# A change to a kernel

A Trainium2 kernel in raw Bass. Each change is traced through the code before it is run; then its result is given, and at the end why.

## The reference

~~~python
import numpy as np
import jax
import jax.numpy as jnp
def _softmax(x, axis=-1):
    return jax.nn.softmax(x, axis=axis)
def _gelu(x):
    return jax.nn.gelu(x, approximate=True)
def _silu(x):
    return jax.nn.silu(x)
def _sigmoid(x):
    return jax.nn.sigmoid(x)
def _layernorm(x, axis=-1, eps=1e-05):
    m = jnp.mean(x, axis=axis, keepdims=True)
    v = jnp.var(x, axis=axis, keepdims=True)
    return (x - m) / jnp.sqrt(v + eps)
def _scatter_add(tgt, idx, src, axis=0):
    return tgt.at[idx].add(src)
def _segment_sum(src, seg, n):
    return jax.ops.segment_sum(src, seg, n)
kernel_name = 'mk_gnn_resnorm_d2_gnn_r32_40d893'
def setup_inputs(seed: int=0):
    np.random.seed(seed)
    _w = jnp.asarray
    def _rec_inputs():
        import jax
        import jax.numpy as jnp
        _gk = jax.random.key(seed)
        x = -0.0003713 + 1 * jax.random.normal(jax.random.fold_in(_gk, 1), (3125, 128), jnp.float32)
        src = jax.random.randint(jax.random.fold_in(_gk, 2), (100000,), 0, 3125, jnp.int32)
        dst = jnp.minimum((3125 * jax.random.uniform(jax.random.fold_in(_gk, 3), (100000,)) ** 2.0).astype(jnp.int32), 99999)
        _o = jnp.argsort(dst, stable=True)
        src = src[_o]
        dst = dst[_o]
        edge_attr_64 = -5.16925e-05 + 1.00005 * jax.random.normal(jax.random.fold_in(_gk, 11), (100000, 64), jnp.float32)
        edge_type_8 = jax.random.randint(jax.random.fold_in(_gk, 13), (100000,), 0, 8, jnp.int32)
        return (x, src, dst, edge_attr_64, edge_type_8)
    x, src, dst, edge_attr_64, edge_type_8 = _rec_inputs()
    def _L0_gnn_setup():
        import jax, jax.numpy as jnp
        import numpy as np
        N_NODES = 3125
        N_EDGES = 50000
        IN_CH = 128
        OUT_CH = 128
        EDGE_DIM = 64
        key = jax.random.key(seed)
        ks = jax.random.split(key, 7)
        x = jax.random.normal(ks[0], (N_NODES, IN_CH), dtype=jnp.float32)
        edge_index = jax.random.randint(ks[1], (2, N_EDGES), 0, N_NODES, dtype=jnp.int64)
        edge_attr = jax.random.normal(ks[2], (N_EDGES, EDGE_DIM), dtype=jnp.float32)
        lim1 = 1.0 / np.sqrt(IN_CH)
        W_lin = jax.random.uniform(ks[3], (IN_CH, OUT_CH), minval=-lim1, maxval=lim1, dtype=jnp.float32)
        b_lin = jax.random.uniform(ks[4], (OUT_CH,), minval=-lim1, maxval=lim1, dtype=jnp.float32)
        lim2 = 1.0 / np.sqrt(EDGE_DIM)
        W_edge = jax.random.uniform(ks[5], (EDGE_DIM, OUT_CH), minval=-lim2, maxval=lim2, dtype=jnp.float32)
        b_edge = jax.random.uniform(ks[6], (OUT_CH,), minval=-lim2, maxval=lim2, dtype=jnp.float32)
        return {'x': x, 'edge_index': edge_index, 'edge_attr': edge_attr, 'W_lin': W_lin, 'b_lin': b_lin, 'W_edge': W_edge, 'b_edge': b_edge}
    _L0_gnn_all = _L0_gnn_setup()
    _L0_gnn_in = {k: v for k, v in _L0_gnn_all.items() if k in ('W_lin', 'b_lin', 'W_edge', 'b_edge')}
    del _L0_gnn_all
    def _L1_gnn_setup():
        import jax, jax.numpy as jnp
        import numpy as np
        N = 3125
        E = 18750
        R = 8
        F = 128
        H = 128
        def rgcn_conv(x, src, dst, etype, W, root, bias):
            n, r = (x.shape[0], W.shape[0])
            msg = x[src]
            seg = dst * r + etype
            sums = jax.ops.segment_sum(msg, seg, num_segments=n * r)
            cnt = jax.ops.segment_sum(jnp.ones((src.shape[0],), dtype=x.dtype), seg, num_segments=n * r)
            h = (sums / jnp.maximum(cnt, 1.0)[:, None]).reshape(n, r, -1)
            return jnp.einsum('nrf,rfo->no', h, W) + x @ root + bias
        key = jax.random.key(seed)
        ks = jax.random.split(key, 12)
        s = 0.05
        x = jax.random.normal(ks[0], (N, F), dtype=jnp.float32)
        edge_index = jax.random.randint(ks[1], (2, E), 0, N, dtype=jnp.int64)
        edge_type = jnp.sort(jax.random.randint(ks[2], (E,), 0, R, dtype=jnp.int64))
        return {'x': x, 'edge_index': edge_index, 'edge_type': edge_type, 'W1': jax.random.normal(ks[3], (R, F, H), dtype=jnp.float32) * s, 'root1': jax.random.normal(ks[4], (F, H), dtype=jnp.float32) * s, 'b1': jax.random.normal(ks[5], (H,), dtype=jnp.float32) * s, 'W2': jax.random.normal(ks[6], (R, H, H), dtype=jnp.float32) * s, 'root2': jax.random.normal(ks[7], (H, H), dtype=jnp.float32) * s, 'b2': jax.random.normal(ks[8], (H,), dtype=jnp.float32) * s, 'W3': jax.random.normal(ks[9], (R, H, H), dtype=jnp.float32) * s, 'root3': jax.random.normal(ks[10], (H, H), dtype=jnp.float32) * s, 'b3': jax.random.normal(ks[11], (H,), dtype=jnp.float32) * s}
    _L1_gnn_all = _L1_gnn_setup()
    _L1_gnn_in = {k: v for k, v in _L1_gnn_all.items() if k in ('W1', 'root1', 'b1', 'W2', 'root2', 'b2', 'W3', 'root3', 'b3')}
    del _L1_gnn_all
    return {'x': x, 'src': src, 'dst': dst, 'edge_attr_64': edge_attr_64, 'edge_type_8': edge_type_8, 'L0_gnn_W_lin': _L0_gnn_in['W_lin'], 'L0_gnn_b_lin': _L0_gnn_in['b_lin'], 'L0_gnn_W_edge': _L0_gnn_in['W_edge'], 'L0_gnn_b_edge': _L0_gnn_in['b_edge'], 'L1_gnn_W1': _L1_gnn_in['W1'], 'L1_gnn_root1': _L1_gnn_in['root1'], 'L1_gnn_b1': _L1_gnn_in['b1'], 'L1_gnn_W2': _L1_gnn_in['W2'], 'L1_gnn_root2': _L1_gnn_in['root2'], 'L1_gnn_b2': _L1_gnn_in['b2'], 'L1_gnn_W3': _L1_gnn_in['W3'], 'L1_gnn_root3': _L1_gnn_in['root3'], 'L1_gnn_b3': _L1_gnn_in['b3']}
def reference(x, src, dst, edge_attr_64, edge_type_8, L0_gnn_W_lin, L0_gnn_b_lin, L0_gnn_W_edge, L0_gnn_b_edge, L1_gnn_W1, L1_gnn_root1, L1_gnn_b1, L1_gnn_W2, L1_gnn_root2, L1_gnn_b2, L1_gnn_W3, L1_gnn_root3, L1_gnn_b3):
    import jax
    import jax.numpy as jnp
    def _L0_gnn_ref(x, edge_index, edge_attr, W_lin, b_lin, W_edge, b_edge):
        import jax, jax.numpy as jnp
        import numpy as np
        N_NODES = 3125
        N_EDGES = 50000
        IN_CH = 128
        OUT_CH = 128
        EDGE_DIM = 64
        h = x @ W_lin + b_lin
        row, col = (edge_index[0], edge_index[1])
        x_j = h[col]
        msg = x_j + (edge_attr @ W_edge + b_edge)
        aggr = jax.ops.segment_sum(msg, row, num_segments=h.shape[0])
        return jax.nn.relu(aggr)
    def _L1_gnn_ref(x, edge_index, edge_type, W1, root1, b1, W2, root2, b2, W3, root3, b3):
        import jax, jax.numpy as jnp
        import numpy as np
        N = 3125
        E = 18750
        R = 8
        F = 128
        H = 128
        def rgcn_conv(x, src, dst, etype, W, root, bias):
            n, r = (x.shape[0], W.shape[0])
            msg = x[src]
            seg = dst * r + etype
            sums = jax.ops.segment_sum(msg, seg, num_segments=n * r)
            cnt = jax.ops.segment_sum(jnp.ones((src.shape[0],), dtype=x.dtype), seg, num_segments=n * r)
            h = (sums / jnp.maximum(cnt, 1.0)[:, None]).reshape(n, r, -1)
            return jnp.einsum('nrf,rfo->no', h, W) + x @ root + bias
        src, dst = (edge_index[0], edge_index[1])
        u = jax.nn.relu(rgcn_conv(x, src, dst, edge_type, W1, root1, b1))
        u = jax.nn.relu(rgcn_conv(u, src, dst, edge_type, W2, root2, b2))
        return rgcn_conv(u, src, dst, edge_type, W3, root3, b3)
    edge_index = jnp.stack([src, dst])
    x = _layernorm(x + _L0_gnn_ref(x, edge_index, edge_attr_64, L0_gnn_W_lin, L0_gnn_b_lin, L0_gnn_W_edge, L0_gnn_b_edge), axis=-1)
    x = _layernorm(x + _L1_gnn_ref(x, edge_index, edge_type_8, L1_gnn_W1, L1_gnn_root1, L1_gnn_b1, L1_gnn_W2, L1_gnn_root2, L1_gnn_b2, L1_gnn_W3, L1_gnn_root3, L1_gnn_b3), axis=-1)
    return x
_drawn_inputs = setup_inputs
def setup_inputs(seed=0):
    import zlib
    import numpy as np
    out = dict(_drawn_inputs(seed))
    spreads = {}
    factors = {}
    for name, (base, spread) in spreads.items():
        noise = np.random.default_rng([zlib.crc32(name.encode()), seed]).standard_normal(out[name].shape)
        drawn = base * np.exp(spread * noise) if base else spread * noise
        out[name] = jnp.asarray(drawn.astype(out[name].dtype))
    for name, factor in factors.items():
        out[name] = (out[name] * factor).astype(out[name].dtype)
    return out
~~~

## The kernel

This version passes the check below. Parts that the changes do not touch are left out, as marked.

~~~python
from contextlib import ExitStack
import concourse.bass as bass
from concourse import mybir
F32 = mybir.dt.float32
F16 = mybir.dt.float16
U8 = mybir.dt.uint8
BF16 = mybir.dt.bfloat16
I32 = mybir.dt.int32
ALU = mybir.AluOpType
ACT = mybir.ActivationFunctionType
AX = mybir.AxisListType
ET = mybir.EngineType
P = 128
D = 128
# ... lines 15 to 20 left out
def ds(start, size):
    return bass.ds(start, size)
def gnn_resnorm(nc, x, src, dst, edge_attr, edge_type, W_lin, b_lin, W_edge, b_edge, W1, root1, b1,
# ... lines 24 to 26 left out
    NW = -(-N // P)
# ... lines 28 to 37 left out
    SUM = D + EA1
# ... lines 39 to 46 left out
    assert TC % NB == 1 and EC % 2 == 0 and COLS % NB == 0 and NW % 2 == 1
    assert 0 < SPARE and SPARE % 2 == 0 and SPARE // 2 <= P // ZB
    assert FULL % CH == 0 and 0 < FULL
    assert FREE_WIN >= NW and COLS < 1 << CB and (E + P - 1) < 1 << 24
    BLK = 4
# ... lines 52 to 54 left out
    PADDED = E + CELLS * (BLK - 1)
    SUPER = P * BLK
    NS = (PADDED + NW * (SUPER - BLK)) // SUPER
    NS = -(-NS // 10) * 10
    HI = NS * BLK
# ... lines 60 to 65 stand in the diff
    KEYBITS = 13
    SORT_AT = 9400
    LOWEST = 71
    NOKEY = (1 << KEYBITS) - 1
    GC = 16
# ... lines 71 to 77 left out
    RB = 6
    assert Q == 100 and F == 50 and CELLS <= NOKEY and HI <= 1024 and TA % 3 == 0 and TA3 <= 512 and AG % 4 == 1
    assert COLS % GC == 0 and GROUPS % 2 == 1 and LEAD % 2 == 0 and EC % 2 == 0 and BUILDS % 2 == 0 and BUILDS < GROUPS
    assert NS == SPG * (TC // NB) and SPG % 4 == 2 and TA < 2048 and NS <= 512 and SPH * BLK * R * 3 <= 512
    ctx = ExitStack()
    with ctx:
        def sb(name, shape, dt=F32):
            return ctx.enter_context(nc.sbuf_tensor(name, shape, dt))
        def sem(name):
            return ctx.enter_context(nc.semaphore(name))
        slot_rows = nc.dram_tensor("slot_rows", [SLOTS + NW * P + COLS, PAY], F32).ap()
        slot_blocks = slot_rows.rearrange("(b r) f -> b (r f)", r=P // ZB)
        codes = nc.dram_tensor("codes", [-(-TA // P) * P, P], U8).ap()
        code_groups = codes[0:TA, :].rearrange("(g k) p -> g (k p)", k=BLK)
# ... lines 92 to 95 left out
        def words(tensor, start, size, dt=F32):
            return tensor[:, start:start + size] if dt == F32 else tensor[:, start:start + size].bitcast(dt)
        iota_h = sb("iota_h", [P, TA], F16)
# ... lines 99 to 102 left out
        before = sb("before", [P, P])
# ... lines 104 to 110 left out
        part_i = sb("part_i", [P, 1], I32)
# ... lines 112 to 116 left out
        tiles_i = sb("tiles_i", [P, NW], I32)
        base_i = sb("base_i", [P, NW], I32)
# ... lines 119 to 125 left out
        clear_idx = sb("clear_idx", [P, ZB], I32)
# ... lines 127 to 129 left out
        row_st = sb("row_st", [P, NB, CH], I32)
        idx_st = sb("idx_st", [P, NB, CH], I32)
        tile_bucket = sb("tile_bucket", [1, 3, TA3], I32)
        super_win = sb("super_win", [1, NS], I32)
        slot_lo = sb("slot_lo", [P, HI])
        slot_w = sb("slot_w", [P, HI])
        a_code = sb("a_code", [P, TA], F16)
        block_idx = sb("block_idx", [P, NS], I32)
# ... lines 138 to 148 left out
        in_win = words(y_sb, 0, HALF, F16)
        count_to = words(y_sb, HALF, HALF, F16)
        key_bits = words(y_sb, 0, COLS * KEYBITS // 2, F16).rearrange("p (c b) -> p c b", b=KEYBITS)
# ... lines 152 to 192 left out
        pick_t = words(y_sb, at, TA, F16).rearrange("p (b t) -> p b t", b=2)
        at += TA
        slot_i = words(y_sb, at, HI, I32)
        at += HI
        slot_j = words(y_sb, at, HI, I32)
        at += HI
        code = words(y_sb, at, HI // 2, F16)
        at += HI // 2
        slot_used = words(y_sb, at, HI)
        at += HI
        slot_lo2 = words(y_sb, at, HI // 2, F16)
        at += HI // 2
        sel_t = words(y_sb, at, SPH * R).rearrange("p (s r) -> p s r", r=R)
        at += SPH * R
        sel_tw = words(y_sb, at, SPH * BLK * R * 3)
        at += SPH * BLK * R * 3
        w_sum = words(y_sb, at, SPH * BLK)
        at += SPH * BLK
        win_st = words(y_sb, at, 2 * SUM).rearrange("p (b f) -> p b f", b=2)
        at += 2 * SUM
        hT = words(y_sb, at, NB * P).rearrange("p (b m) -> p b m", b=NB)
        at += NB * P
        assert at <= pairs_at - 2 * NS, at
        MID = 18816
        mid = sb("mid", [P, MID])
        at = 0
        def take(size, dt=F32):
            nonlocal at
            at += size
            assert at <= MID
            return words(mid, at - size, size, dt)
        raw = take(3 * COLS, I32).rearrange("p (a c) -> p a c", a=3)
        key, key2 = take(COLS, I32), take(COLS, I32)
        win_h = take(COLS // 2, F16)
        behind = take(COLS)
        row_of = take(COLS, I32)
# ... lines 229 to 233 left out
        pos_i, pos_a, pos_b, pos_c = (take(GC, I32) for _ in range(4))
# ... lines 235 to 253 left out
        cell_i = take(F, I32)[0:Q, :]
# ... lines 255 to 257 left out
        tw_i = take(1, I32)[0:Q, :]
        ta_col = take(4)[0:F, :]
        started_b = take(NS)[0:Q, :]
        started_a = take(TA, F16)[0:F, :].rearrange("p (b t) -> p b t", b=2)
# ... lines 262 to 265 left out
        block_i, block_a, block_n = take(NS, I32), take(NS, I32), take(NS, I32)
# ... lines 267 to 269 left out
        sums = take(NW * SUM)
        h = sums[:, 0:NW * D]
        nodes = take(NW * D)
        kept_hT = take(NW * P)
        w_rel = take(3 * (R + 1) * D).rearrange("p (l f) -> p l f", l=3)
        late = at
        a_pick = take(4 * BLK * P).rearrange("p (b m) -> p b m", b=4)
# ... lines 277 to 283 stand in the diff
        at = MID - TILES
        assert at >= max(late, sort_end)
        tile_win = take(TILES, I32)[0:1, :]
        ps = ctx.enter_context(nc.psum_tensor("ps", [P, 8, 512], F32))
        ps_flat = ps[:, :, :].rearrange("p a b -> p (a b)")
# ... lines 289 to 296 left out
        assert ACC == 7 and 2 * SUM <= 512 and CH == 8 and BLK == 4 and 4 * F1 <= 512
        names = ("tails_set iota_made zeros_made pool_const src_in dst_in type_in x_in w_in spare_cleared "
                 "to_clear_made last_cleared dve_step mask_made scan_made behind_made half_made rows_made "
                 "counts_ready offsets_ready term_made term_added start_turned started_made windows_made "
                 "meta_made staged bits_made hist_picked hist_used counted "
                 "rows_summed sums_made tiles_made starts_made cells_made edge_made a_started a_counted b_started "
                 "b_counted cell_picked cell_added diff_made prefix_made table_set masks_made "
                 "qf_picked d_picked turned_q bits_copied q_copied paired same_made looked_up "
# ... lines 305 to 311 stand in the diff
        S = {n: sem(n) for n in names.split()}
        ea_in_sem = [sem(f"ea_loaded{i}") for i in range(2)]
        scattered = [sem(f"scattered{i}") for i in range(NB)]
# ... lines 315 to 321 stand in the diff
        NCONST = 12
# ... lines 323 to 334 stand in the diff
            if not (isinstance(value, int) and value <= 0):
                eng.wait_ge(semaphore, value)
        def in_turns(eng, n, body, turns=2):
            for i in range(turns):
                body(i, i, 0)
            with eng.Fori(1, n // turns) as j:
                for b in range(turns):
                    body(turns * j + b, b, j)
            for i in range(n // turns * turns, n):
                body(i, i % turns, i // turns)
        def staggered(eng, n, stages):
            last = n + max(delay for _, delay in stages)
            begin, end = -(-(last - n + NB) // NB) * NB, n // NB * NB
            assert begin <= end and all(delay >= -1 for _, delay in stages) and n % NB == 1
# ... lines 349 to 370 left out
        def in_turns_led(eng, n, early, late, turns, lead):
            end = (n - lead) // turns
            for i in range(lead):
                early(i, i % turns, i // turns)
            for i in range(turns):
                early(i + lead, (i + lead) % turns, (i + lead) // turns)
                late(i, i, 0)
            with eng.Fori(1, end) as j:
                for b in range(turns):
                    early(turns * j + (b + lead), (b + lead) % turns, j + (b + lead) // turns)
                    late(turns * j + b, b, j)
            for i in range(end * turns, n):
                if i + lead < n:
                    early(i + lead, (i + lead) % turns, (i + lead) // turns)
                late(i, i % turns, i // turns)
# ... lines 386 to 395 left out
        def steps_of(i, b, n):
            if isinstance(i, int) and i == TC - 1:
# ... lines 398 to 401 left out
        def _(sp):
            def edges(k, v, done):
                for p0, p1, n in ((0, 112, COLS), (112, 127, COLS), (127, 128, FULL)):
                    sp.dma_start(raw[p0:p1, k, 0:n],
                                 v[p0 * COLS:(p1 - 1) * COLS + n].rearrange("(p c) -> p c", c=n)
                                 ).then_inc(done, 16)
            sp.wait_ge(S["tails_set"], 1)
# ... lines 409 to 413 left out
            def load_attr(i, par, parts):
                sp.wait_ge(S["staged"], 3 * i + 3)
                for p0, p1 in parts:
                    sp.dma_start(ea_in[p0:p1, par, :], attr_by_col[p0:p1, ds(i * CH * EA, CH * EA)]
# ... lines 418 to 420 left out
            sp.wait_ge(S["zeros_made"], 1)
            sp.dma_start(slot_rows[SLOTS - SPARE * P:SLOTS, :].rearrange("(p i) f -> p (i f)", p=P).rearrange(
                "p (i f) -> p i f", f=SPARE * PAY // 2),
                zeros[:, 0:SPARE * PAY // 2].unsqueeze(1).to_broadcast([P, 2, SPARE * PAY // 2])
                ).then_inc(S["spare_cleared"], 16)
            with sp.Fori(1, FULL // CH // 2) as j:
                for par in range(2):
                    load_attr(2 * j + par, par, ((0, P),))
            with sp.Fori(FULL // CH // 2, EC // 2) as j:
                for par in range(2):
                    load_attr(2 * j + par, par, ((0, 112), (112, P - 1)))
            def load_x():
                sp.wait_ge(S["nodes_cleared"], 1)
                sp.dma_start(nodes[:, 0:(NW - 1) * D].rearrange("p (w f) -> p w f", f=D),
                             x[0:(NW - 1) * P, :].rearrange("(w p) f -> p w f", p=P)).then_inc(S["x_in"], 16)
                sp.dma_start(nodes[0:LAST, (NW - 1) * D:NW * D], x[(NW - 1) * P:N, :]).then_inc(S["x_in"], 16)
            def load_weights():
                sp.dma_start(w_lin[:, :], W_lin).then_inc(S["w_in"], 16)
                sp.dma_start(w_ea[0:EA, :], W_edge).then_inc(S["w_in"], 16)
                for i, b in enumerate((b_lin, b_edge)):
                    sp.dma_start(b_two[EA:EA1, i, :], b.rearrange("(a f) -> a f", a=1)).then_inc(S["w_in"], 16)
                for l, (W, root, b) in enumerate(((W1, root1, b1), (W2, root2, b2), (W3, root3, b3))):
                    sp.dma_start(w_rel[:, l, 0:R * D].rearrange("f (r o) -> f r o", r=R),
                                 W.rearrange("r f o -> f r o")).then_inc(S["w_in"], 16)
                    sp.dma_start(w_rel[:, l, R * D:(R + 1) * D], root).then_inc(S["w_in"], 16)
                    sp.dma_start(bias[l][:, :], b.rearrange("(a f) -> a f", a=1)).then_inc(S["w_in"], 16)
            for b in range(NB):
                sp.wait_ge(scattered[b], 16 * CH * -(-(EC - b) // NB))
            sp.wait_ge(S["sort_done"], 1)
            def load_slots(i, b, n):
                sp.wait_ge(S["slots_used"], i + 1)
                sp.dma_start(slots[b][:, :, D:D + PAY],
                             slot_chunks[ds(i, 1), :, :, :].squeeze(0)
                             ).then_inc(slots_in[b], 16)
                if isinstance(i, int) and i == NB - 1:
                    load_x()
                    load_weights()
            in_turns(sp, TC, load_slots, NB)
            last = TA // P
            sp.wait_ge(S["codes_made"], 2)
            sp.dma_start(codes[0:last * P, :].rearrange("(q t) p -> t q p", t=P),
                         code_st[:, 0:last * P].rearrange("t (q p) -> t q p", p=P)).then_inc(S["codes_stored"], 16)
# ... lines 463 to 477 stand in the diff
            for w in range(0, NW - 1, 8):
                sp.wait_ge(S["out_made"], w + 8)
                sp.dma_start(out[w * P:(w + 8) * P, :].rearrange("(w p) f -> p w f", p=P),
                             h[:, w * D:(w + 8) * D].rearrange("p (w f) -> p w f", f=D)).then_inc(S["out_in"], 16)
            sp.wait_ge(S["out_made"], NW)
            sp.dma_start(out[(NW - 1) * P:N, :], h[0:LAST, (NW - 1) * D:NW * D]).then_inc(S["out_in"], 16)
            sp.wait_ge(S["out_in"], 16 * (NW // 8 + 1))
        @block.gpsimd
        def _(pool):
# ... lines 487 to 492 left out
            nc.gpsimd.iota(iota_h[:, :], pattern=[[1, TA]], base=0, channel_multiplier=0,
# ... lines 494 to 518 left out
            def scatter(i, b, n):
                pool.wait_ge(S["staged"], 3 * i + 9)
                pool.sem_inc(S["chunk_begun"], 1)
# ... lines 522 to 525 left out
            in_turns(pool, EC, scatter, NB)
            def gather_x(i, b, n):
                pool.wait_ge(S["idx_made"], i + 1)
                pool.sem_inc(S["chunk_begun"], 1)
# ... lines 530 to 534 left out
            in_turns(pool, TC, gather_x, NB)
# ... lines 536 to 545 left out
        def _(act):
            act.sem_inc(S["staged"], 6)
            act.sem_inc(S["y_taken_act"], 2)
            def copy(o, i, func=ACT.Copy, **kw):
                return nc.scalar.activation(o, i, func, **kw)
            def build_rows(i, par, loaded, b, n):
# ... lines 552 to 556 left out
                if isinstance(i, int) and i == 0:
                    act.wait_ge(S["meta_made"], 1)
                copy(st[:, :, EA:PAY], meta[:, ds(i * CH * META, CH * META)].rearrange("p (k f) -> p k f", f=META)
                     ).then_inc(S["staged"], 1)
                if isinstance(i, int) and i == 0:
                    act.wait_ge(S["rows_made"], 1)
                copy(row_st[:, b, :], row_of[:, ds(i * CH, CH)]).then_inc(S["staged"], 1)
# ... lines 564 to 610 left out
            def stage_sums(w, b, n):
                act.wait_ge(S["n_turned"], w + 1)
                copy(win_st[:, b % 2, :], sums[:, ds(w * SUM, SUM)]).then_inc(S["n_staged"], 1)
            def copy_turned_sums(w, b, n):
                par = b % 2
                act.wait_ge(S["n_turned"], w + 3)
                act.wait_ge(S["n_made"], w + 1)
                copy(hT[:, par, :], ps[:, 6, 0:P])
                copy(hT[0:EA1, 2 + par, :], ps[0:EA1, 6, P:2 * P]).then_inc(S["n_copied"], 1)
# ... lines 620 to 624 left out
            for l in range(3):
                for w in range(NW + 1):
                    if w < NW:
                        act.wait_ge(S["h_turned"], l * NW + w + 1)
                        copy(kept_hT[:, w * P:(w + 1) * P], ps[:, w % 2, 0:P], ACT.Relu if l else ACT.Copy
                             ).then_inc(S["h_copied"], 1)
                    if w:
# ... lines 632 to 643 stand in the diff
                    act.wait_ge(stored[b], stored_before(l + 1, b))
                def square_of(s, b, n):
                    wait_used(act, S["b_picked_act"], s + (l * NS - 1))
                    copy(square[:, b % 2, :], iota[:, :], ACT.Square, bias=neg_lo[:, ds(s, 1)]
                         ).then_inc(S["b_squared"], 1)
                def pick_last(s, b, n):
                    act.wait_ge(S["b_squared"], s + (l * NS + 1))
                    wait_used(act, S["b_used"], s + (l * NS - 1))
                    copy(b_sel[:, b % 2, BLK - 1, :], square[:, b % 2, :], ACT.Relu, bias=slot_w[:, ds(s * BLK + (BLK - 1), 1)],
                         scale=neg_w[:, ds(s, 1)]).then_inc(S["b_picked_act"], 1)
                in_turns_led(act, NS, square_of, pick_last, RB, 1)
# ... lines 655 to 663 left out
        def _(pe):
            pe.sem_inc(S["slots_used"], NB)
            pe.sem_inc(S["hist_used"], 2)
            pe.sem_inc(S["perm_used"], 8)
            pe.sem_inc(S["s_used"], 2)
            for name in ("term_added", "n_made", "n_turned"):
                pe.sem_inc(S[name], 2)
# ... lines 671 to 678 left out
            def values(table, at, size, limit, why):
                _, w = nc.values_load_multi_w_load_instructions(
                    table[0:1, ds(at, size)], engines=[ET.PE], min_val=0, max_val=limit,
# ... lines 682 to 693 left out
            def add_terms(w, par, n):
                pe.wait_ge(S["term_made"], w + 1)
                for q in range(2):
                    at = ds(w * COLS + q * HC, HC)
# ... lines 698 to 701 left out
            in_turns(pe, NW, add_terms)
# ... lines 703 to 713 left out
            in_turns(pe, GROUPS, count_group)
# ... lines 715 to 815 left out
            def look_back(s, par, q, n):
# ... lines 817 to 820 left out
                for k in range(BLK):
                    m = whole(LOOK[:, ((q % SPH) * BLK + k) * R * 3:((q % SPH) * BLK + k + 1) * R * 3],
                              sel_sT[:, par, P * k:P * (k + 1)],
                              inv_parts[:, ds(w * R, R), :].rearrange("p r o -> p (r o)"))
                m.then_inc(S["s_looked"], 1)
            def step(s, par, q, n):
# ... lines 827 to 837 left out
                elif not (isinstance(s, int) and s == 0):
                    look_back(s - 1, 1 - par, SPG - 1, n - 1)
            def general(i, b, n):
                steps = steps_of(i, b, n)
                pe.wait_ge(S["sel_made"], i + 1)
                for half in range(2):
                    pe.wait_ge(gathered[b][half], 16 * (CH // 2) * n + 16 * (CH // 2))
                    for k in range(half * CH // 2, (half + 1) * CH // 2):
                        if k % 2 == 0:
                            pe.wait_ge(S["tile_added"], i * CH + k + CH - 2)
                        m = whole(ps[:, (k // 2) % 2, SUM * (k % 2):SUM * (k % 2 + 1)], sel_f[:, b % 2, k, :],
                                  slots[b][:, k, 0:SUM])
                        if k % 2:
                            m.then_inc(S["pair_made"], 1)
                    if half:
                        pe.wait_ge(S["pair_made"], i * (CH // 2) + CH // 2)
                        pe.sem_inc(S["slots_used"], 1)
                    for at in steps[1:] if half else steps[:1]:
                        step(*at)
            in_turns(pe, TC, general, NB)
            look_back(NS - 1, (NS - 1) % 2, SPG - 1, TC // NB - 1)
            pe.wait_ge(S["a_coded"], 1)
            for q in range(-(-TA // P)):
                n = min(P, TA - q * P)
                t = nc.tensor.transpose(CODES_T[0:n, q * P:(q + 1) * P], a_code[:, q * P:q * P + n], ident_h[:, :])
            t.then_inc(S["codes_turned"], 1)
            pe.wait_ge(S["bias_made"], 1)
            pe.wait_ge(S["w_in"], 16 * 13)
            def turn_sums(w, b, n):
                pe.wait_ge(S["n_staged"], w + 1)
                nc.tensor.transpose(ps[:, 6, 0:P], win_st[:, b % 2, 0:D], ident[:, :])
                nc.tensor.transpose(ps[0:EA1, 6, P:2 * P], win_st[:, b % 2, D:SUM], ident[:, :]
                                    ).then_inc(S["n_turned"], 1)
            def node_sums(w, b, n):
                pe.wait_ge(S["n_copied"], w + 1)
                wait_used(pe, S["n_taken"], w)
                nc.tensor.matmul(ps[:, 7, 0:D], hT[:, b % 2, :], w_lin[:, :], start=True, stop=False)
                nc.tensor.matmul(ps[:, 7, 0:D], hT[0:EA1, 2 + b % 2, :], w_ea[:, :], start=False,
                                 stop=True).then_inc(S["n_made"], 1)
            staggered(pe, NW, ((turn_sums, 0), (node_sums, 0)))
            for l in range(3):
# ... lines 879 to 891 left out
                            m = whole(ps[:, 2 + 2 * ((w - 1) % 2) + q, :], kept_hT[:, (w - 1) * P:w * P],
                                      w_rel[:, l, 512 * q:512 * (q + 1)])
                        m.then_inc(S["y_made"], 1)
                pe.wait_ge(S["y_taken_act"], NW * (l + 1) + 2)
# ... lines 896 to 916 stand in the diff
                                     skip_group_check=True)
                for bank in range(ACC):
                    n = min(512, NW * D - 512 * bank)
                    add(ps[:, bank, 0:n], ones[0:1, :], bias[l][:, :].unsqueeze(1).to_broadcast([1, n // D, D]))
                windows = []
                def relational(s, b, n):
                    if b == 0:
                        many = min(RB, NS - s) if isinstance(s, int) else RB
                        windows[:] = values(super_win, s, many, NW - 1, CLAMPED)
# ... lines 926 to 929 left out
                    for k in range(BLK):
                        m = add(ps_flat[:, ds(w * D, D)], b_sel[:, b % 2, k, :], rows[:, b, D * k:D * (k + 1)])
                    m.then_inc(S["b_used"], 1)
                in_turns(pe, NS, relational, RB)
        @block.vector
        def _(dve):
            dve.sem_inc(S["tile_added"], CH)
            dve.sem_inc(S["y_taken_dve"], 2)
# ... lines 938 to 959 left out
            def rank(between):
                bits(key[:, :], raw[:, 0, :], 7, ALU.arith_shift_right)
                then(v.tensor_copy(win_h[:, :], key[:, :]))
                def mask(w):
                    v.tensor_scalar(in_win[:, ds(w * COLS, COLS)], win_h[:, :], iota_w[:, ds(w, 1)], None,
                                    ALU.is_equal).then_inc(S["mask_made"], 1)
                def scan(w):
                    at = ds(w * COLS, COLS)
# ... lines 968 to 993 left out
                def term(w, par, n):
                    at = ds(w * COLS, COLS)
                    dve.wait_ge(S["term_added"], w + 1)
                    for part, of in enumerate((base_lo, base_hi)):
                        v.tensor_scalar(diag[:, par, part, :], ident_h[:, :], of[:, ds(w, 1)], None, ALU.mult)
                    v.tensor_tensor(count_to[:, at], count_to[:, at], in_win[:, at], ALU.mult
                                    ).then_inc(S["term_made"], 1)
                in_turns(dve, NW, term)
# ... lines 1002 to 1004 left out
                dve.sem_inc(S["rows_made"], 1)
# ... lines 1006 to 1043 left out
            def pick_qf(g, par, done):
                pick_of(pick_q[par], in_pairs(q_h[:, ds(g * GC, GC)]), Q)
                pick_of(pick_f[par][:, :, 0:F, :], in_pairs(f_h[:, ds(g * GC, GC)]), F).then_inc(S[done], 1)
# ... lines 1047 to 1064 left out
            dve.sem_inc(S["bits_made"], 1)
# ... lines 1066 to 1099 left out
            dve.sem_inc(S["rows_summed"], 1)
# ... lines 1101 to 1108 left out
            dve.sem_inc(S["tiles_made"], 1)
# ... lines 1110 to 1119 left out
            dve.sem_inc(S["cells_made"], 1)
# ... lines 1121 to 1167 left out
            dve.sem_inc(S["table_set"], 1)
# ... lines 1169 to 1183 left out
            def place(g, par):
                def wait_step(k):
                    dve.wait_ge(S["pos_step"], 7 * g + k)
                dve.wait_ge(S["mult_made"], GB * g + GB)
                v.tensor_reduce(pos_f[:, :], looked[:, par, :, :], AX.X, ALU.add).then_inc(S["pos_step"], 1)
                wait_step(1)
                v.tensor_copy(pos_i[:, :], pos_f[:, :]).then_inc(S["pos_step"], 1)
                wait_step(2)
                v.tensor_scalar(pos_a[:, :], pos_i[:, :], 9, 2, ALU.arith_shift_right, ALU.logical_shift_left
                                ).then_inc(S["pos_step"], 1)
                v.tensor_scalar(pos_b[:, :], pos_i[:, :], BLK - 1, None, ALU.bitwise_and).then_inc(S["pos_step"], 1)
                v.tensor_scalar(pos_c[:, :], pos_i[:, :], 2, P - 1, ALU.arith_shift_right, ALU.bitwise_and
                                ).then_inc(S["pos_step"], 1)
                wait_step(5)
                v.scalar_tensor_tensor(hi_f[:, par, :], pos_a[:, :], 1.0, pos_b[:, :], ALU.mult, ALU.add
                                       ).then_inc(S["pos_step"], 1)
                v.tensor_copy(lo_f[:, par, :, :], in_pairs(pos_c[:, :])).then_inc(S["pos_step"], 1)
            def pick_place(g, par, b):
                for i in range(4):
# ... lines 1203 to 1205 left out
                    v.tensor_scalar(pick_hi[ci % 8], iota_h[:, 0:HI], hi_f[:, par, ci:ci + 1],
                                    mult[:, ds(c, 1)], ALU.is_equal, ALU.mult).then_inc(S["hi_picked"], 1)
            def sort_picks(g, par, pair, g0):
                for b in range(GB):
# ... lines 1210 to 1219 left out
                    if b == 1 and 1 <= g0 <= GROUPS:
                        dve.wait_ge(S["pos_step"], 7 * g)
# ... lines 1222 to 1250 left out
            dve.sem_inc(S["slots_made"], 1)
            dve.sem_inc(S["sort_done"], 1)
            then(v.memset(sums[:, :], 0.0))
            v.memset(nodes[:, (NW - 1) * D:NW * D], 0.0).then_inc(S["nodes_cleared"], 1)
# ... lines 1255 to 1264 left out
            def weigh(m):
# ... lines 1266 to 1271 left out
                for q in range(SPH):
                    t = v.tensor_tensor(sel_tw[:, q * BLK * R * 3:(q + 1) * BLK * R * 3].rearrange(
# ... lines 1274 to 1276 left out
                                        sel_t[:, q, :].unsqueeze(1).unsqueeze(3).to_broadcast([P, BLK, R, 3]), ALU.mult)
# ... lines 1278 to 1283 left out
                v.tensor_tensor(slot_w[:, ds(s0 * BLK, SPH * BLK)], w_sum, slot_used[:, ds(s0 * BLK, SPH * BLK)],
                                ALU.mult).then_inc(S["b_weighted"], 1)
            def pick_step(s, par, q, n):
                dve.wait_ge(S["s_used"], s + 1)
                pick_of(sel_s[:, par, :, :, :], in_pairs(slot_lo2[:, ds(s * BLK, BLK)]), P)
                v.scalar_tensor_tensor(pick_b[:, par, :, :], block_of[:, :, :], block_j[:, ds(s, 1)],
                                       code[:, ds(s * BLK, BLK)].unsqueeze(1).to_broadcast([P, JB, BLK]),
                                       ALU.is_equal, ALU.mult)
                v.tensor_scalar(pick_t[:, par, :], iota_h[:, :], block_t[:, ds(s, 1)], None, ALU.is_equal
# ... lines 1293 to 1295 left out
                elif q == 0 and not (isinstance(s, int) and s == 0):
                    weigh(2 * n - 1)
            def take_chunk(i, b, n):
# ... lines 1299 to 1301 left out
                _, w = nc.values_load_multi_w_load_instructions(
                    tile_win[0:1, ds(i * CH, CH)], engines=[ET.DVE], min_val=0, max_val=NW - 1,
                    skip_runtime_bounds_check_because=CLAMPED)
                for k in range(CH):
                    if k % 2 == 0:
                        dve.wait_ge(S["pair_made"], i * (CH // 2) + k // 2 + 1)
                    to = sums[:, ds(w[k] * SUM, SUM)]
                    dve.wait_ge(S["tile_added"], i * CH + k + CH)
                    v.tensor_tensor(to, to, ps[:, (k // 2) % 2, SUM * (k % 2):SUM * (k % 2 + 1)], ALU.add
# ... lines 1311 to 1323 left out
            for q in range(3):
                m = v.tensor_copy(a_code[:, q * TA3:(q + 1) * TA3], ps[:, 5 + q, 0:TA3])
            m.then_inc(S["a_coded"], 1)
            dve.wait_ge(S["codes_turned"], 1)
            whole_tiles = TA // P * P
            v.tensor_scalar(code_st[:, 0:whole_tiles], CODES_T[:, 0:whole_tiles], 1.0, None, ALU.mult
                            ).then_inc(S["codes_made"], 1)
            rest = (slice(0, TA - whole_tiles), slice(whole_tiles, whole_tiles + P))
            v.tensor_scalar(code_st[rest], CODES_T[rest], 1.0, None, ALU.mult).then_inc(S["codes_made"], 1)
            dve.wait_ge(S["w_in"], 16 * 13)
            v.tensor_tensor(w_ea[EA:EA1, :], b_two[EA:EA1, 0, :], b_two[EA:EA1, 1, :], ALU.add
                            ).then_inc(S["bias_made"], 1)
            dve.wait_ge(S["x_in"], 32)
            def add_node_sums(w, b, n):
                dve.wait_ge(S["n_made"], w + 3)
                at = nodes[:, ds(w * D, D)]
                v.scalar_tensor_tensor(at, ps[:, 7, 0:D], 0.0, at, ALU.max, ALU.add).then_inc(S["n_taken"], 1)
                dve.wait_ge(S["n_taken"], w + 1)
                dve.sem_inc(S["stat_begun"], 1)
                v.bn_stats(stats[:, 6 * b:6 * b + 6], at).then_inc(S["n_stat"], 1)
                dve.wait_ge(S["n_stat"], w + 1)
                dve.sem_inc(S["stat_begun"], 1)
                v.bn_aggr(mv[:, 2 * b:2 * b + 2], stats[:, 6 * b:6 * b + 6]).then_inc(S["bn_step"], 1)
            def norm_window(w, b, n):
# ... lines 1348 to 1350 left out
                at = nodes[:, ds(w * D, D)]
                v.tensor_scalar(at, at, mv[:, 2 * b:2 * b + 1], rstd[:, b:b + 1], ALU.subtract, ALU.mult
                                ).then_inc(S["h_made"], 1)
            staggered(dve, NW, ((add_node_sums, 1), (norm_window, 1)))
            for l in range(3):
                for w in range(NW):
                    dve.wait_ge(S["y_made"], l * NW + w + 1)
# ... lines 1358 to 1374 stand in the diff
                    wait_used(dve, S["b_used"], s + (l * NS - 1))
                    for k in range(BLK - 1):
                        m = v.tensor_scalar(b_sel[:, b % 2, k, :], iota[:, 0:P], slot_lo[:, ds(s * BLK + k, 1)],
                                            slot_w[:, ds(s * BLK + k, 1)], ALU.is_equal, ALU.mult)
                    m.then_inc(S["b_picked"], 1)
                in_turns(dve, NS, weighted_one_hots, RB)
# ... lines 1381 to 1385 left out
            for b in range(ACC):
                n = min(512, NW * D - 512 * b)
                at = ds(512 * b, n)
# ... lines 1389 to 1422 left out
~~~

## The check

Each version is built for the chip and then run in the instruction-level simulator with its race detector on. The run must end, and the outputs must be finite and agree with the reference within bounds. A version can fail by a data race, a semaphore race, a deadlock, NaN or inf, wrong values, a read of memory that it has not written, or a refusal by the build. The simulator fills memory that was never written with NaN and refuses most reads of bytes that still belong to an earlier tile.

## Change 1, to the kernel above

~~~diff
--- before.py
+++ after.py
@@ -60,6 +60,7 @@
     TA = (PADDED + NW * R * (P - BLK)) // P
     TA = -(-TA // BLK) * BLK
     AG = TA // BLK
+    QUADS = -(-AG // 4)
     TA3 = TA // 3
     SLOTS_A = TA * P
     JB = P // BLK
@@ -277,7 +278,10 @@
         code_st = take(4 * BLK * D)[:, 0:-(-TA // P) * P // 4].bitcast(U8)
         at -= 4 * BLK * D
         a_out = take(4 * BLK * D).rearrange("p (b f) -> p b f", b=4)
-        a_codes = [t[:, :].bitcast(U8)[:, q * BLK * P:(q + 1) * BLK * P] for t in (a_code, iota_h) for q in range(4)]
+        code_quads = [words(sums, NW * D + q * BLK * P, BLK * P) for q in range(2)]
+        code_rows = [t[:, 0:2 * BLK * P].bitcast(F32) for t in (a_code, iota_h)]
+        a_codes = [t.bitcast(U8)[:, q * BLK * P:(q + 1) * BLK * P] for t in code_rows for q in range(4)]
+        assert NW * D + 2 * BLK * P <= NW * SUM and 2 * BLK * P <= TA
         at = late
         rows = take(RB * BLK * D).rearrange("p (b f) -> p b f", b=RB)
         b_sel = take(2 * BLK * P).rearrange("p (b k m) -> p b k m", b=2, k=BLK)
@@ -305,7 +309,7 @@
                  "column_counted table_copied mult_made columns_used lo_picked hi_picked perm_used "
                  "sort_done slots_made slots_used idx_made "
                  "sel_made pair_made tile_added s_picked s_turned s_copied s_used s_looked s_taken b_weighted w_step "
-                 "a_coded codes_turned codes_made codes_stored pos_step bias_made nodes_cleared chunk_begun n_staged n_turned n_copied n_made "
+                 "a_coded codes_turned codes_made codes_stored codes_spread pos_step bias_made nodes_cleared chunk_begun n_staged n_turned n_copied n_made "
                  "n_taken n_stat bn_step stat_begun sd_made rstd_made h_made h_made_act h_turned h_copied "
                  "y_made y_taken_act y_taken_dve a_picked a_made a_taken_dve a_taken_act "
                  "b_picked b_squared b_picked_act b_used neg_made out_made out_in")
@@ -315,7 +319,7 @@
         slots_in = [sem(f"slots_in{i}") for i in range(NB)]
         gathered = [[sem(f"gathered{i}_{half}") for half in range(2)] for i in range(NB)]
         stored = [sem(f"stored{i}") for i in range(4)]
-        code_in = [sem(f"code_in{i}") for i in range(8)]
+        code_in = [sem(f"code_in{i}") for i in range(2)]
         b_gathered = [sem(f"b_gathered{i}") for i in range(RB)]
         sums_of = ps[0:Q, 5, :]
         bucket_of = tile_bucket[0:1, :, :].rearrange("p q t -> p (q t)")
@@ -323,12 +327,12 @@
         block = ctx.enter_context(nc.Block())
         def stored_before(l, b):
             return 16 * l * -(-(AG - b) // 4)
-        def code_in_before(l, b):
-            return 16 * l * -(-(AG - b) // 8)
+        def code_in_before(l, q):
+            return 16 * l * -(-(QUADS - q) // 2)
         def b_gathered_before(l, b):
             return 16 * l * -(-(NS - b) // RB)
-        def taken_before(l, par):
-            return l * -(-(AG - par) // 2)
+        def taken(l, b, n):
+            return l * QUADS + n if b == 0 else l * (AG - QUADS) + 3 * (n - 1) + b
         def column(picks, c):
             return picks[:, c // 2, :, c % 2]
         def wait_used(eng, semaphore, value):
@@ -463,15 +467,20 @@
             sp.dma_start(codes[last * P:TA, :], code_st[0:TA - last * P, last * P:(last + 1) * P]
                          ).then_inc(S["codes_stored"], 16)
             sp.wait_ge(S["codes_stored"], 32)
+            sp.wait_ge(S["n_staged"], NW)
             for l in range(3):
                 def load_codes(g, b, n):
-                    wait_used(sp, S["a_picked"], g + (l * AG - 7))
-                    sp.dma_start(a_codes[b], code_groups[ds(g, 1), :].to_broadcast([P, BLK * P])
-                                 ).then_inc(code_in[b], 16)
+                    if b % 4:
+                        return
+                    q = b // 4
+                    wait_used(sp, S["codes_spread"], l * QUADS + 2 * n + q - 1)
+                    many = AG % 4 if isinstance(g, int) and g == AG - 1 else 4
+                    sp.dma_start(code_quads[q].bitcast(U8)[0:P:P // 4, 0:many * BLK * P],
+                                 code_groups[ds(g, many), :].rearrange("(o g) c -> o (g c)", o=1).to_broadcast(
+                                     [4, many * BLK * P])).then_inc(code_in[q], 16)
                 def store_msgs(g, b, n):
-                    par = b % 2
-                    done = S["a_taken_act"] if par else S["a_taken_dve"]
-                    sp.wait_ge(done, taken_before(l, par) + (4 * n + b // 2 + 1))
+                    done = S["a_taken_act"] if b % 4 else S["a_taken_dve"]
+                    sp.wait_ge(done, taken(l, b % 4, 2 * n + b // 4 + 1))
                     sp.dma_start(msg_groups[ds(g, 1), :, :, :].squeeze(0),
                                  a_out[:, b % 4, :].rearrange("p (i f) -> p i f", f=D)).then_inc(stored[b % 4], 16)
                 in_turns_led(sp, AG, load_codes, store_msgs, 8, 7)
@@ -632,12 +641,12 @@
                         act.wait_ge(S["y_made"], l * NW + w)
                         copy(y_of[:, 0:R // 2, w - 1, :], ps[:, 2 + 2 * ((w - 1) % 2), :].rearrange(
                             "p (r f) -> p r f", f=D)).then_inc(S["y_taken_act"], 1)
-                def take_odd(g, b, n):
-                    if b % 2:
+                def take_rest(g, b, n):
+                    if b:
                         act.wait_ge(S["a_made"], g + (l * AG + 1))
                         wait_used(act, stored[b], 16 * n + stored_before(l, b))
                         copy(a_out[:, b, :], ps[:, 2 + b, :]).then_inc(S["a_taken_act"], 1)
-                in_turns(act, AG, take_odd, 4)
+                in_turns(act, AG, take_rest, 4)
                 if l == 0:
                     act.wait_ge(S["neg_made"], 1)
                 for b in range(4):
@@ -896,21 +905,19 @@
                 pe.wait_ge(S["y_taken_dve"], NW * (l + 1) + 2)
                 buckets = []
                 def make_msgs(g, b, n):
-                    par = b % 2
                     if b == 0:
                         many = BLK if isinstance(g, int) and g == AG - 1 else 4 * BLK
                         buckets[:] = values(bucket_of, g * BLK, many, NW * R - 1, BUCKET)
                     at = buckets[b * BLK:b * BLK + BLK]
                     pe.wait_ge(S["a_picked"], g + (l * AG + 1))
-                    wait_used(pe, S["a_taken_act"] if par else S["a_taken_dve"],
-                              2 * n + (b // 2 + taken_before(l, par) - 1))
+                    wait_used(pe, S["a_taken_act"] if b else S["a_taken_dve"], taken(l, b, n))
                     for k in range(BLK):
                         m = whole(ps[:, 2 + b, P * k:P * (k + 1)], a_pick[:, b, P * k:P * (k + 1)],
                                   y_sb[:, ds(at[k] * D, D)])
                     m.then_inc(S["a_made"], 1)
                 in_turns(pe, AG, make_msgs, 4)
-                pe.wait_ge(S["a_taken_act"], taken_before(l + 1, 1))
-                pe.wait_ge(S["a_taken_dve"], taken_before(l + 1, 0))
+                pe.wait_ge(S["a_taken_act"], (l + 1) * (AG - QUADS))
+                pe.wait_ge(S["a_taken_dve"], (l + 1) * QUADS)
                 for w in range(NW):
                     nc.tensor.matmul(ps_flat[:, w * D:(w + 1) * D], kept_hT[:, w * P:(w + 1) * P],
                                      w_rel[:, l, R * D:(R + 1) * D], start=w % 4 == 0, stop=False,
@@ -1358,17 +1365,23 @@
                     v.tensor_copy(y_of[:, R // 2:R, w, :], ps[:, 3 + 2 * (w % 2), :].rearrange("p (r f) -> p r f", f=D)
                                   ).then_inc(S["y_taken_dve"], 1)
                 def pick_slots(g, b, n):
-                    par = b % 2
-                    dve.wait_ge(code_in[b], 16 * n + (code_in_before(l, b) + 16))
+                    if b % 4 == 0:
+                        q = b // 4
+                        many = AG % 4 if isinstance(g, int) and g == AG - 1 else 4
+                        dve.wait_ge(code_in[q], 16 * n + (code_in_before(l, q) + 16))
+                        wait_used(dve, S["a_picked"], g + (l * AG - 4))
+                        v.stream_shuffle(code_rows[q][:, 0:many * P], code_quads[q][:, 0:many * P], [0] * 32
+                                         ).then_inc(S["codes_spread"], 1)
+                        dve.wait_ge(S["codes_spread"], 2 * n + (l * QUADS + q + 1))
                     wait_used(dve, S["a_made"], g + (l * AG - 3))
                     v.tensor_scalar(a_pick[:, b % 4, :], a_codes[b], -1.0, part[:, 0:1], ALU.add, ALU.is_equal
                                     ).then_inc(S["a_picked"], 1)
-                def take_even(g, b, n):
-                    if b % 2 == 0:
+                def take_first(g, b, n):
+                    if b % 4 == 0:
                         dve.wait_ge(S["a_made"], g + (l * AG + 1))
                         wait_used(dve, stored[b % 4], 16 * (2 * n + b // 4) + stored_before(l, b % 4))
                         v.tensor_copy(a_out[:, b % 4, :], ps[:, 2 + b % 4, :]).then_inc(S["a_taken_dve"], 1)
-                in_turns_led(dve, AG, pick_slots, take_even, 8, 3)
+                in_turns_led(dve, AG, pick_slots, take_first, 8, 3)
                 for b in range(4):
                     dve.wait_ge(stored[b], stored_before(l + 1, b))
                 def weighted_one_hots(s, b, n):
~~~

### Trace

1. Hunks in order.
   - `QUADS = -(-AG // 4)` is added.
   - `code_quads` (two 512-word pieces of `sums`), `code_rows` (F32 views of `a_code` and `iota_h`) and `a_codes` (byte views of those rows) are defined.
   - Semaphore `codes_spread` is added; `code_in` shrinks from 8 to 2; `code_in_before` is recounted; `taken` replaces `taken_before`.
   - SP waits `n_staged`, loads four groups at once to partitions 0, 32, 64, 96, and stores with a new split of takes.
   - ACT takes three groups of four; PE waits are recounted for banks 2 to 5.
   - DVE spreads codes with `stream_shuffle`, picks from the spread rows, and takes one group of four.

2. Sizes. The lines defining R and CELLS are left out. With 8 relations, NW = 25 and CELLS = 100·50 = 5000, PADDED is 115000, TA is (115000 + 200·124)//128 = 1092, and AG is 273. This fits the asserts `AG % 4 == 1` and `TA % 3 == 0`. QUADS is 69, an odd number. SUM = 128 + 65 = 193, so `sums` has 4825 columns.

3. Space. `code_quads` covers columns 3200 to 4223 of `sums`, within 4825. `h` is `sums[:, 0:NW * D]`, columns 0 to 3199, so the output and `h` do not meet it. Each piece is 2048 bytes, which is four groups of 512 codes. `2 * BLK * P` = 1024 ≤ 1092 F16 elements gives 2048 bytes per code row. No new allocation is made.

4. Do the quads overwrite live sums? The first load follows `sp.wait_ge(S["n_staged"], NW)`. Each `stage_sums` copy increments that semaphore once, and it is the last printed reader of the window sums in `sums`. Count 25 therefore means all windows were copied to `win_st`. The printed chain to that count needs no later SP work, because `x` and the weights are issued earlier.

5. Unwritten bytes: the DMA writes only four partitions, but the shuffle reads all 128. `then(v.memset(sums[:, :], 0.0))` wrote the remaining rows, so the read is of initialised data. Every quadrant takes its own lane 0 by `[0] * 32`, which is a fresh copy of the codes on each of partitions 0, 32, 64, 96.

6. SP loop: `in_turns_led(sp, 273, …, 8, 7)` has end = 33. Loads start at g = 0, 4 (lead), 8, 12 (first turns), then j = 1..32 reaches g = 268 at b = 4, n = 33. The tail issues g = 272 as an int with n = 34 and `many` = 1. Groups 268 to 271 load with `many` = 4. No access passes group 272.

7. Quad reuse inside a layer: load k = 2n + q waits `codes_spread` ≥ 69l + k − 1, which covers quad k − 2. At k = 2 that is 1; at k = 68 it is 67. Only one load per `code_in` is in flight, since the spread of the previous one waited for its 16.

8. Across layers: quad 68 uses buffer 0, and the next layer's quad 0 also uses buffer 0 with a wait of only 69l − 1. Does this race? Before it, SP runs `store_msgs(272)`, which waits `a_taken_dve` ≥ 69(l−1) + 69. That take on DVE follows the picking of 272, which follows the spread of quad 68. The store's wait closes it.

9. `code_in` counts: `code_in_before` gives 35 loads per layer for q = 0 and 34 for q = 1. DVE waits 16n + that + 16: quad 0 needs 16, quad 68 needs 560, and layer 1's quad 0 needs 576. All agree with the increments.

10. Row reuse on DVE: at g = 8, `a_picked` ≥ 273l + 4 covers groups 0 to 3, the readers of row 0. At a layer's start the wait is 273l − 4, which misses group 272, a reader of row 0. DVE had already run `take_first(272)`, which waits `a_made` for 272, and PE made that after `a_picked` for 272. The spread itself is awaited by `codes_spread` ≥ 2n + 69l + q + 1 before picking.

11. First write of the rows: PE's transposes of `a_code` end before `dve.wait_ge(S["codes_turned"], 1)`. `iota_h` was already surrendered to code bytes at this place before the change. The former writer was a DMA behind `codes_stored`; the DVE shuffle follows `code_in`, hence the same point.

12. Takes: ACT handles b = 1, 2, 3, which is 204 per layer; DVE handles 69. For group 4n + b, `taken(l, b, n)` is 204l + 3(n−1) + b, the count after group 4(n−1) + b. For n = 0, l = 0 the value is −2, −1, 0 and `wait_used` skips it. For b = 0 it is 69l + n. Stores call it with n + 1, so group 5 waits for ACT count 4: groups 1, 2, 3, 5. The PE end waits are 204(l+1) and 69(l+1). These match.

13. Deadlock: DVE's `pick_slots(i+3)` needs `a_made` through i − 1, whose bank users i − 5 are earlier takes. SP's load of group i + 7 needs the spread at group i − 1; DVE reaches it after taking i − 5, whose `a_out` user i − 9 SP has already stored. DVE waiting for quad g needs SP past store g − 8, while DVE has already taken up to g − 4. No cycle appears.

14. Operands: the DMA steps 32 rows only in dim 0, and its last dim is contiguous. The source merges contiguous group rows before broadcasting. The Trainium skill lists `STREAM_SHUFFLE` on VectorE, with a constraint on routing between quadrants; this one stays inside each quadrant. Input and output both start at partition 0.

15. Does moving bytes as F32 alter them? `a_codes` − 1 is compared with `part`, so codes run 0 to 128. Four codes make one word. A trailing zero can make a subnormal, and third byte 128 with fourth byte 127 makes 0x7F80xxxx, a NaN pattern when the low codes are nonzero. Random sources could give one or two such words among some 23000 full blocks. A lane permutation needs no arithmetic, and `a_codes` reads the result as bytes. Whether the simulator objects to such a float on the way is not fixed by a printed line, so it remains a risk rather than a finding.

16. Weighing: buffer, row, bank and store counts all close, including the odd-quad layer change. The riskiest new access is the shuffle of packed codes as F32 into a row just picked from. Its order closes on the `a_picked` wait and on `take_first(272)`, and its bits on the permutation being a pure move. The forecast is a pass, with a non-finite packed word as the leading alternative.

Verdict before the run: it passes the check (chance of passing: 69 in 100).

### Result

The version produced NaN or inf.

~~~text
NonfiniteError: mid has 4 nan elements, 0.006103515625%
~~~

## Trying a fix

Step 15 named this risk. The message's 4 elements at 0.006103515625% imply 65536, the 128 × 512 words of `code_quads` in `mid` that `v.stream_shuffle` reads. One packed NaN word on partitions 0, 32, 64, 96 gives four. The shuffle needs integer elements below 2^24: bytes, not I32 words.

~~~diff
--- before.py
+++ after.py
@@ -1371,5 +1371,6 @@
                         dve.wait_ge(code_in[q], 16 * n + (code_in_before(l, q) + 16))
                         wait_used(dve, S["a_picked"], g + (l * AG - 4))
-                        v.stream_shuffle(code_rows[q][:, 0:many * P], code_quads[q][:, 0:many * P], [0] * 32
+                        v.stream_shuffle(code_rows[q].bitcast(U8)[:, 0:many * BLK * P],
+                                         code_quads[q].bitcast(U8)[:, 0:many * BLK * P], [0] * 32
                                          ).then_inc(S["codes_spread"], 1)
                         dve.wait_ge(S["codes_spread"], 2 * n + (l * QUADS + q + 1))
~~~

Unsigned bytes have no NaN pattern, and codes up to 128 survive a conversion through fp32 exactly. `many * BLK * P` bytes cover the same range as `many * P` words, so addresses, waits and semaphore counts stay unchanged. The new risk is that the build or simulator refuses one-byte elements in `stream_shuffle`; a numeric or ordering fault hidden by the first stop is a smaller risk. Chance of passing: 79 in 100.

The patched version passed the check.

The run confirms that reading the codes as bytes cures the fault in the simulator; the patched version was not run on a chip. The simulator reported a NaN in the operand, and no printed run shows whether the F32 shuffle would have changed the moved bytes. It gives up moving four codes per element, so each shuffle names four times as many elements; loads and takes keep the change. "The shuffle needs integer elements below 2^24" is stronger than the run: it shows that U8 suffices, and no printed run tried I32.

## Why change 1 failed

An instruction's operand dtype decides how its bytes are read, even when it only permutes lanes. The Trainium skill's VectorE page gives fp32 internals, with integers exact only below 2^24; codes of at most 128 stay exact under that rule. Before the change a DMA filled each group's `a_codes` view on every partition and `v.tensor_scalar` read it as U8, so these packed codes were never an instruction's F32 operand.

The trace in hindsight. Step 15 found the pattern and then set it aside: "it remains a risk rather than a finding". Step 16 forecast a pass that leaned on the permutation being a pure move. The check already lists "NaN or inf" as a failure apart from "wrong values", and `code_rows` with `.bitcast(F32)` and the F32 default of `words` make the shuffle a float instruction over byte data.

Step 15's own estimate pointed the other way. If low positions are roughly uniform over 128 values, the pair 128, 127 has odds near 1 in 16384. Over about 23000 full blocks that is about 1.4 expected words, so none at all is the less likely case, near one in four. With those odds, a 69 percent chance of passing needed a simulator that more likely than not lets a NaN operand through, and the check's own list gave no ground for that.

Step 14 checked the DMA's strides and the shuffle's partitions, but not the shuffle's dtype. The patched version changes that dtype and none of the waits or counts, and it passes, so the counts in steps 6 to 12 hold. Step 5 holds too: the patched version reads the same rows and passes.

To carry over. When a change moves packed bytes through an instruction on a float view, work out which byte values make an exponent of all ones (255 in F32) and how many such elements the data should hold; the simulator's finite check judges the view's dtype even where a VectorE instruction only moves bits.
